# A change to a kernel

A Trainium2 kernel in raw Bass. Each change is traced through the code before it is run; then its result is given, and at the end why.

## The inputs

From the reference program:

~~~python
kernel_name = 'mk_gnn_resnorm_d4_gnn_r8_2f9f11'
~~~

The reference program's inputs, by name, type and shape:

~~~text
x: float32 [12500, 128]
src: int32 [200000]
dst: int32 [200000]
edge_attr_64: float32 [200000, 64]
edge_type_3: int32 [200000]
edge_weight: float32 [200000]
L0_gnn_bn1_gamma: float32 [128]
L0_gnn_bn1_beta: float32 [128]
L0_gnn_bn1_mean: float32 [128]
L0_gnn_bn1_var: float32 [128]
L0_gnn_W1: float32 [128, 128]
L0_gnn_b1: float32 [128]
L0_gnn_bn2_gamma: float32 [256]
L0_gnn_bn2_beta: float32 [256]
L0_gnn_bn2_mean: float32 [256]
L0_gnn_bn2_var: float32 [256]
L0_gnn_W2: float32 [256, 128]
L0_gnn_b2: float32 [128]
L1_gnn_We1: float32 [64, 128]
L1_gnn_be1: float32 [128]
L1_gnn_We2: float32 [128, 128]
L1_gnn_be2: float32 [128]
L1_gnn_Wt: float32 [1, 128]
L1_gnn_bt: float32 [128]
L1_gnn_Wn1: float32 [256, 128]
L1_gnn_bn1: float32 [128]
L1_gnn_Wn2: float32 [128, 128]
L1_gnn_bn2: float32 [128]
L2_gnn_W1: float32 [128, 128]
L2_gnn_b1: float32 [128]
L2_gnn_W2: float32 [128, 128]
L2_gnn_b2: float32 [128]
L3_gnn_Wq: float32 [128, 128]
L3_gnn_Wk: float32 [128, 128]
L3_gnn_Wv: float32 [128, 128]
L3_gnn_attn_lin: float32 [1, 4, 64]
L3_gnn_edge_embed_table: float32 [3, 128]
L3_gnn_Wout: float32 [128, 128]
L3_gnn_bout: float32 [128]
~~~

## The kernel

This version passes the check below. Parts that the changes do not touch are left out, as marked.

~~~python
import concourse.bass as bass
from concourse import mybir
from contextlib import ExitStack
F32, I32, BF16 = mybir.dt.float32, mybir.dt.int32, mybir.dt.bfloat16
ALU = mybir.AluOpType
ACT = mybir.ActivationFunctionType
AX = mybir.AxisListType
N, F, E = 12500, 128, 200000
H, HD, KINDS, EC = 4, 32, 3, 64
NP, NW, WB = 125, 100, 10
NPAIR = NW // (2 * WB)
TE = 128
FULL, REM = E // TE, E % TE
# ... lines 14 to 17 left out
CHT, CHR = FULL // TE, FULL % TE
BP, BC = 112, NT // 112
# ... lines 20 to 23 left out
BN_EPS, LN_EPS, DEN_EPS, MAX_FLOOR, FAR = 1e-3, 1e-5, 1e-10, -100.0, 2.0 ** 100
SLOPE = 0.2
RW = F + 2 * H
TW = F + H + KINDS * H
NACC = 99 * 128
AW = F + 4
NACCS = 4
CLEARS = 9
# ... lines 32 to 34 left out
        self.sem, self.base = sem, 0
    def at(self, n):
        return self.base + n
    def close(self, n):
        self.base += n
class Chain:
    def __init__(self, eng, count, per=0, i=0):
        self.eng, self.count, self.offset, self.n = eng, count, per * i if per else 0, 0
    def link(self, instruction):
        self.n += 1
        instruction.then_inc(self.count.sem, 1)
        self.eng.wait_ge(self.count.sem, self.count.base + self.n + self.offset)
# ... lines 47 to 50 left out
def build(nc, a, out, ctx):
    def sb(name, shape, dt=F32, at=ctx):
        return at.enter_context(nc.sbuf_tensor(name, shape, dt))
    def dram(name, shape):
        return nc.dram_tensor(name, shape, F32, kind="Internal").ap()
    def count(name):
        return Count(ctx.enter_context(nc.semaphore(name)))
    x_state = [dram(f"x_state{n}", [N, F]) for n in range(2)]
    table = [dram(f"table{n}", [N, F]) for n in range(2)]
    table3 = dram("table3", [N, TW])
    runs = dram("runs", [TE * NT, F])
    runs3 = dram("runs3", [TE * NT, RW])
# ... lines 63 to 68 left out
    acc = [dram(f"acc{k}", [NACC, AW]) for k in range(NACCS)]
    kd_edge = dram("kd_edge", [NCH * TE * TE + NP * TE, H])
    kd_rows = dram("kd_rows", [N, H])
    ident = sb("ident", [128, 128])
    iota_run = sb("iota_run", [128, 128])
    ones = sb("ones", [128, 128])
    kd_node = sb("kd_node", [NP, NW, H])
    zeros = sb("zeros", [128, 128])
    eps_ln = sb("eps_ln", [128, 1])
# ... lines 78 to 80 left out
    through = sb("through", [128, NT])
    last_row = sb("last_row", [BP, BC], I32)
    node_row = sb("node_row", [NP, NW + 2 * WB], I32)
    degree = sb("degree", [NP, NW])
    inv_count = sb("inv_count", [NP, NW])
    dinv = sb("dinv", [NP, NW])
# ... lines 87 to 91 left out
    row_buf = sb("row_buf", [NP, 2, WB], I32)
    ps = ctx.enter_context(nc.psum_tensor("ps", [128, 8 * 512], F32))
    def bank(n, k=1):
        return ps[:, n * 512:(n + k) * 512]
    loaded = [count(f"loaded{s}") for s in range(2)]
    stored = [count(f"stored{s}") for s in range(2)]
    tab_stored = [count(f"tab_stored{s}") for s in range(2)]
    gathered = [count(f"gathered{s}") for s in range(4)]
    idx_ready = [count(f"idx_ready{s}") for s in range(4)]
    onehot_ready = [count(f"onehot_ready{s}") for s in range(2)]
    sums_ready = [count(f"sums_ready{s}") for s in range(2)]
    evacuated = [count(f"evacuated{s}") for s in range(2)]
    scattered = [count(f"scattered{k}") for k in range(NACCS)]
# ... lines 105 to 110 stand in the diff
             "variance deviation normed normed_turned normed_turned_out table_product table_out "
# ... lines 112 to 118 stand in the diff
        t = sb("w_" + name, shape)
        mat[name] = t
        loads.append((t, src))
        return t
    loads = []
    for n in ("bn1_gamma", "bn1_beta", "bn1_mean", "bn1_var"):
        weight(n, [F, 1], a["L0_gnn_" + n].rearrange("(p o) -> p o", o=1))
    for n in ("bn2_gamma", "bn2_beta", "bn2_mean", "bn2_var"):
# ... lines 127 to 129 left out
    for n, key in (("b1_rows", "L0_gnn_b1"), ("b2_rows", "L0_gnn_b2"), ("nb1_rows", "L1_gnn_bn1"),
                   ("nb2_rows", "L1_gnn_bn2"), ("gcn_b2_rows", "L2_gnn_b2"), ("bout_rows", "L3_gnn_bout")):
# ... lines 132 to 149 left out
    bn2_scale, bn2_shift = sb("bn2_scale", [F, 2]), sb("bn2_shift", [F, 2])
    score_w = sb("score_w", [F, (2 + KINDS) * H])
# ... lines 152 to 174 left out
        def _(dve):
            nc.vector.memset(edge_i[:, 0, CHT:NCH, :], int(PAD_DST))
            nc.vector.memset(edge_i[:, 1:3, CHT:NCH, :], 0)
        @block.sync
        def _(sp):
            for t, s in loads:
                full = t[:, :] if len(t.shape) == 2 else t[:, :, :]
                sp.dma_start(full, s, allow_slow_non_contiguous=True).then_inc(setup_dma.sem, 16)
            setup_dma.close(16 * len(loads))
            sp.wait_ge(setup_dma.sem, setup_dma.at(0))
    with nc.Block() as block:
        @block.sync
        def _(sp):
            n = 0
            for k, key in enumerate(("dst", "src", "edge_type_3")):
                v = a[key]
                whole, rest = CHT * TE * TE, CHR * TE
# ... lines 192 to 201 left out
        def _(act):
            act.wait_ge(c["dve_setup"].sem, c["dve_setup"].at(2))
            nc.scalar.activation(bn1_scale[:, :], bn1_shift[:, :], ACT.Sqrt)
            nc.scalar.activation(bn2_scale[:, :], bn2_shift[:, :], ACT.Sqrt).then_inc(c["act_setup"].sem, 1)
# ... lines 206 to 233 left out
    with nc.Block() as block:
        @block.vector
        def _(dve):
# ... lines 237 to 253 left out
            for k in range(NCH):
                wide = min(TE, NT - k * TE)
# ... lines 256 to 259 left out
                                          ).then_inc(c["x_turned_out"].sem, 1)
            dve_chain.close(ch.n)
        @block.tensor
        def _(pe):
            pe.wait_ge(c["dve_setup"].sem, c["dve_setup"].at(1))
            for k in range(NCH):
                for j, s in enumerate((edge_f[:, 0, k, :], edge_f[:, 1, k, :], ranks[:, k, :])):
                    n = 3 * k + j
                    if n >= 8:
                        pe.wait_ge(c["x_turned_out"].sem, c["x_turned_out"].at(n - 7))
                    nc.tensor.transpose(bank(n % 8)[:, 0:128], s, ident[:, :]).then_inc(c["pe_setup"].sem, 1)
# ... lines 271 to 325 left out
        def _(sp):
            sp.wait_ge(c["pool_setup"].sem, c["pool_setup"].at(4))
            wide = NACC // 128 // CLEARS
            sp.dma_start(by_run.rearrange("(p a b) f -> p a (b f)", p=128, a=CLEARS),
                         blank[:, 0:wide * F].unsqueeze(1).to_broadcast([128, CLEARS, wide * F])).then_inc(setup_dma.sem, 16)
            setup_dma.close(16)
            sp.wait_ge(setup_dma.sem, setup_dma.at(0))
# ... lines 333 to 340 left out
                pe.wait_ge(c["x_turned_out"].sem, c["x_turned_out"].at(q + 1))
                nc.tensor.matmul(bank(4 + q)[:, 0:WIDE], pick[:, 1, :], rank_T[:, q * WIDE:(q + 1) * WIDE],
                                 start=True, stop=True).then_inc(c["normed_turned"].sem, 1)
# ... lines 344 to 356 left out
                        ins.then_inc(c["x_turned_out"].sem, 1)
            ins.then_inc(c["dve_setup"].sem, 1)
            dve.wait_ge(c["dve_setup"].sem, c["dve_setup"].at(1))
            dve.sem_inc(c["x_turned_out"].sem, 1)
            for q in range(4):
                dve.wait_ge(c["normed_turned"].sem, c["normed_turned"].at(q + 1))
# ... lines 363 to 407 left out
    before = sb("before", [NP, NP], at=work)
# ... lines 409 to 451 left out
            nc.vector.tensor_copy(held[:, :], tmp_n[:, NW - 1:NW]).then_inc(c["x_turned_out"].sem, 1)
            dve.wait_ge(c["x_turned"].sem, c["x_turned"].at(1))
# ... lines 454 to 471 left out
        def _(pe):
            pe.wait_ge(c["pool_setup"].sem, c["pool_setup"].at(1))
            pe.wait_ge(c["x_turned_out"].sem, c["x_turned_out"].at(1))
            nc.tensor.matmul(bank(0)[0:NP, 0:1], before[:, :], held[:, :], start=True, stop=True
                             ).then_inc(c["x_turned"].sem, 1)
# ... lines 477 to 492 left out
        def _(act):
            nc.scalar.activation(dinv[:, :], dinv[:, :], ACT.Sqrt)
# ... lines 495 to 502 left out
    def nodes(t):
        return t.rearrange("(p w) f -> p w f", p=NP)
    def rows(t, wide=F):
        return t[0:NP, :].unsqueeze(1).to_broadcast([NP, WB, wide])
    def by_window(t, i, s):
        return t[:, bass.ds(i * 2 * WB + s * WB, WB)].unsqueeze(2).to_broadcast([NP, WB, F])
    def node_phase(kind, x_in, x_out, tab_in, tab_out, pre_only=False):
        buf = ExitStack()
        wide = RW if kind == "L3" else F
        run_rows = runs3 if kind == "L3" else runs
        xb = sb(kind + "_xb", [NP, 2, WB, F], at=buf)
        agg = sb(kind + "_agg", [NP, 2, WB, wide], at=buf)
        own = sb(kind + "_own", [NP, 2, WB, F], at=buf)
        res = sb(kind + "_res", [NP, WB, F], at=buf)
        nx = sb(kind + "_nx", [NP, 2, WB, F], at=buf)
        stats = sb(kind + "_stats", [NP, WB, 6], at=buf)
        mv = sb(kind + "_mv", [NP, WB, 2], at=buf)
        std = sb(kind + "_std", [NP, WB], at=buf)
        turned = sb(kind + "_turned", [F, 2, WB, NP], at=buf)
        tw = TW if kind == "L2b" else F
        tab = sb(kind + "_tab", [NP, 2, WB, tw], at=buf)
        fac = sb(kind + "_fac", [NP, WB, 3 * H], at=buf) if kind == "L3" else None
        pT = bank(0, 3)[:, 0:WB * 128].rearrange("p (w n) -> p w n", w=WB)
        pM = bank(3, 3)[:, 0:WB * 128].rearrange("p (w n) -> p w n", w=WB)
        pS = bank(6, 1)[:, 0:WB * 20].rearrange("p (w n) -> p w n", w=WB)
        has_agg = kind not in ("pre", "L0")
        parts = sb(kind + "_parts", [NP, 2, NACCS, WB, AW], at=buf) if kind == "L0" else None
        has_x = kind != "L2a"
        has_own = kind in ("L2a", "L2b")
        has_norm = kind in ("L0", "L1", "L2b", "L3")
        has_table = kind != "L3"
        n_loads = 16 * (has_x + has_own + NACCS * (kind == "L0"))
        dve_per = 0
        def window(i, s):
            return bass.ds(i * 2 * WB + s * WB, WB)
        with nc.Block() as block:
# ... lines 539 to 551 left out
                        sp.wait_ge(c["normed"].sem, c["normed"].at(2 * i + s + 1))
                        sp.dma_start(nodes(x_out)[:, window(i, s), :], nx[:, s, :, :]).then_inc(stored[s].sem, 16)
                    if has_table and kind != "pre":
                        sp.wait_ge(c["table_out"].sem, c["table_out"].at(2 * i + s + 1))
# ... lines 556 to 561 left out
                        sp.wait_ge(c["batch_done"].sem, c["batch_done"].at(2 * i + s + 1))
# ... lines 563 to 576 left out
                            pool.wait_ge(c["table_out"].sem, c["table_out"].at(2 * i + s + 1))
# ... lines 578 to 599 left out
                def turn(source, s, ready, n, done):
                    pe.wait_ge(c[ready].sem, c[ready].at(n))
                    for j in range(WB):
                        ins = nc.tensor.transpose(pT[:, j, 0:NP], source[:, s, j, 0:F] if s is not None else source[:, j, 0:F],
                                                  ident[0:NP, 0:NP])
                    ins.then_inc(c[done].sem, 1)
# ... lines 606 to 613 left out
                                pe.wait_ge(c["x_turned_out"].sem, c["x_turned_out"].at(n + 1))
                            elif kind == "L1":
                                pe.wait_ge(c["normed_turned_out"].sem, c["normed_turned_out"].at(n))
# ... lines 617 to 620 left out
                            pe.wait_ge(c["agg_turned_out"].sem, c["agg_turned_out"].at(n + 1))
                        elif kind == "pre":
                            pe.wait_ge(c["x_turned_out"].sem, c["x_turned_out"].at(n + 1))
                        if kind in ("L0", "L1", "L3"):
                            if has_table:
                                pe.wait_ge(c["table_out"].sem, c["table_out"].at(n))
# ... lines 627 to 631 left out
                                    nc.tensor.matmul(pM[0:NP, j, :], turned[:, 0, j, :], m["W2"][:, 0, :], start=True, stop=False)
                                    ins = nc.tensor.matmul(pM[0:NP, j, :], turned[:, 1, j, :], m["W2"][:, 1, :], start=False, stop=True)
                                else:
                                    ins = nc.tensor.matmul(pM[0:NP, j, :], turned[:, 1, j, :], w[:, :], start=True, stop=True)
                            ins.then_inc(c["product"].sem, 1)
                        if has_norm and has_table:
                            turn(nx, s, "normed", n + 1, "normed_turned")
                            pe.wait_ge(c["normed_turned_out"].sem, c["normed_turned_out"].at(n + 1))
# ... lines 640 to 642 left out
                                pe.wait_ge(c["table_out"].sem, c["table_out"].at(n))
                            elif kind in ("L0", "L1"):
                                pe.wait_ge(c["product_out"].sem, c["product_out"].at(n + 1))
                            else:
                                pe.wait_ge(c["table_out"].sem, c["table_out"].at(n))
# ... lines 648 to 653 left out
                            ins.then_inc(c["table_product"].sem, 1)
            @block.scalar
            def _(act):
                with act.Fori(0, NPAIR) as i:
                    for s in range(2):
# ... lines 659 to 661 left out
                            act.wait_ge(c["x_turned"].sem, c["x_turned"].at(n + 1))
                            act.wait_ge(c["table_product"].sem, c["table_product"].at(n))
                            nc.scalar.activation(turned[:, 0, :, :], pT[:, :, 0:NP], ACT.Identity, bias=sh, scale=sc
                                                 ).then_inc(c["x_turned_out"].sem, 1)
                        if kind == "L3":
                            act.wait_ge(c["exponent"].sem, c["exponent"].at(n + 1))
                            nc.scalar.activation(fac[:, :, H:2 * H], fac[:, :, H:2 * H], ACT.Exp).then_inc(c["exponent_out"].sem, 1)
                        if kind not in ("pre", "L2b"):
                            act.wait_ge(c["agg_turned"].sem, c["agg_turned"].at(n + 1))
                            if kind == "L0":
                                nc.scalar.activation(turned[:, 1, :, :], pT[:, :, 0:NP], ACT.Identity, bias=bn2_shift[:, 1:2],
                                                     scale=bn2_scale[:, 1:2]).then_inc(c["agg_turned_out"].sem, 1)
                            elif kind == "L2a":
                                act.wait_ge(c["table_product"].sem, c["table_product"].at(n))
                                nc.scalar.activation(turned[:, 1, :, :], pT[:, :, 0:NP], ACT.Relu, bias=m["gcn_b1"][:, 0:1]
                                                     ).then_inc(c["agg_turned_out"].sem, 1)
                            elif kind in ("L1", "L3"):
                                nc.scalar.activation(turned[:, 1, :, :], pT[:, :, 0:NP], ACT.Copy
                                                     ).then_inc(c["agg_turned_out"].sem, 1)
                        if kind == "L0":
                            act.wait_ge(c["product_out"].sem, c["product_out"].at(n + 1))
                            nc.scalar.activation(res[:, :, :], res[:, :, :], ACT.Gelu).then_inc(c["activated"].sem, 1)
                        if kind == "L2b":
                            act.wait_ge(c["product_out"].sem, c["product_out"].at(n + 1))
# ... lines 686 to 698 left out
            def _(dve):
# ... lines 700 to 704 left out
                with dve.Fori(0, NPAIR) as i:
                    for s in range(2):
# ... lines 707 to 716 left out
                        if kind == "L0":
                            dve.wait_ge(loaded[s].sem, loaded[s].at(n_loads * (i + 1)))
                            dve.sem_inc(pause.sem, 1)
                            whole = parts[:, s, :, :, :].rearrange("p k w f -> p k (w f)")
# ... lines 721 to 754 left out
                        if kind == "L3":
                            top, f, den = fac[:, :, 0:H], fac[:, :, H:2 * H], fac[:, :, 2 * H:3 * H]
                            got_m, got_d = agg[:, s, :, F + H:F + 2 * H], agg[:, s, :, F:F + H]
# ... lines 758 to 764 left out
                            for j in range(WB):
                                hj = agg[:, s, j, 0:F].rearrange("p (h d) -> p h d", h=H)
# ... lines 767 to 788 left out
                        if has_table:
# ... lines 790 to 796 left out
                            if kind == "L0":
                                nc.vector.tensor_tensor(tab[:, s, :, :], pM[0:NP, :, :], rows(m["nb1_rows"]), ALU.add
                                                        ).then_inc(c["table_out"].sem, 1)
                            if kind in ("L1", "L2a"):
                                nc.vector.tensor_tensor(tab[:, s, :, :], pM[0:NP, :, :], by_window(dinv, i, s), ALU.mult
                                                        ).then_inc(c["table_out"].sem, 1)
                            if kind == "L2b":
                                nc.vector.tensor_copy(tab[:, s, :, 0:F], pM[0:NP, :, :])
                                nc.vector.tensor_copy(kd_node[:, window(i, s), :], pS[0:NP, :, (1 + KINDS) * H:(2 + KINDS) * H])
                                nc.vector.tensor_copy(tab[:, s, :, F:TW], pS[0:NP, :, 0:(1 + KINDS) * H]
                                                      ).then_inc(c["table_out"].sem, 1)
                        if has_agg:
                            ahead = bass.ds((i * 2 + 2) * WB + s * WB, WB)
                            nc.vector.tensor_copy(row_buf[:, s, :], node_row[:, ahead]).then_inc(idx_ready[s].sem, 1)
                        dve.sem_inc(c["batch_done"].sem, 1)
# ... lines 812 to 815 left out
        if has_agg or kind == "pre":
            for s in range(2):
                gathered[s].close(16 * WB * NPAIR)
                idx_ready[s].close(NPAIR + has_agg)
        for s in range(2):
            loaded[s].close(n_loads * NPAIR)
            stored[s].close(16 * NPAIR * has_norm)
            tab_stored[s].close(16 * NPAIR * (has_table and kind != "pre"))
        ran = ["batch_done"]
        ran += {"pre": ["x_turned", "x_turned_out", "residual"],
                "L0": ["x_turned", "x_turned_out", "agg_scaled", "agg_turned", "agg_turned_out", "product", "product_out", "activated"],
                "L1": ["agg_turned", "agg_turned_out", "product", "product_out"],
                "L2a": ["agg_scaled", "agg_turned", "agg_turned_out"],
                "L2b": ["product_out", "activated"],
                "L3": ["exponent", "exponent_out", "agg_scaled", "agg_turned", "agg_turned_out", "product", "residual"]}[kind]
        ran += ["variance", "deviation", "normed"] * has_norm + ["normed_turned", "normed_turned_out"] * (has_norm and has_table)
# ... lines 832 to 837 stand in the diff
    def edge_pass(name, tab_in):
        buf = ExitStack()
        got = sb(name + "_got", [TE, 2, HB, F], at=buf)
        onehot = sb(name + "_onehot", [TE, 2, HB, TE], at=buf)
        sums = sb(name + "_sums", [TE, 2, HB, F], at=buf)
        with nc.Block() as block:
            @block.gpsimd
            def _(pool):
                with pool.Fori(0, NPASS) as i:
                    for s in range(2):
                        pool.wait_ge(idx_ready[s].sem, idx_ready[s].at(i + 1))
                        pool.sem_inc(pause.sem, 1)
                        for t in range(HB):
                            nc.gpsimd.indirect_dma_start(got[:, s, t, :], None, tab_in, bass.IndirectOffsetOnAxis(
                                ap=idx_buf[:, s, t:t + 1], axis=0)).then_inc(gathered[s].sem, 16)
            @block.vector
            def _(dve):
                with dve.Fori(0, NPASS) as i:
                    for s in range(2):
                        dve.wait_ge(sums_ready[s].sem, sums_ready[s].at(4 * i))
                        dve.sem_inc(pause.sem, 1)
                        nc.vector.tensor_copy(idx_buf[:, s, :], src_T[:, halves(i, s)]).then_inc(idx_ready[s].sem, 1)
# ... lines 860 to 864 left out
                        ins.then_inc(onehot_ready[s].sem, 1)
            @block.tensor
            def _(pe):
                with pe.Fori(0, NPASS) as i:
                    for s in range(2):
                        pe.wait_ge(onehot_ready[s].sem, onehot_ready[s].at(i + 1))
                        pe.wait_ge(gathered[s].sem, gathered[s].at(16 * HB * (i + 1)))
# ... lines 872 to 888 left out
            def _(sp):
                with sp.Fori(0, NPASS) as i:
                    for s in range(2):
                        sp.wait_ge(evacuated[s].sem, evacuated[s].at(4 * (i + 1)))
                        sp.dma_start(run_view[:, halves(i, s), :], sums[:, s, :, :]).then_inc(stored[s].sem, 16)
                for s in range(2):
                    sp.wait_ge(stored[s].sem, stored[s].at(16 * NPASS))
# ... lines 896 to 940 left out
            def _(sp):
                with sp.Fori(0, NPASS) as i:
                    for s in range(2):
                        sp.wait_ge(sums_ready[s].sem, sums_ready[s].at(HB * i))
                        sp.sem_inc(pause.sem, 1)
                        source_load(sp, i, s)
                        tile_loads(sp, 0, i, s)
# ... lines 948 to 1080 left out
            def _(pool):
                for k in range(BC):
                    nc.gpsimd.indirect_dma_start(lasts[:, k, :], None, runs, bass.IndirectOffsetOnAxis(
                        ap=last_row[:, k:k + 1], axis=0)).then_inc(gathered[0].sem, 16)
            @block.sync
            def _(sp):
                sp.dma_start(firsts[:, :, :], first_rows).then_inc(loaded[0].sem, 16)
                sp.wait_ge(c["residual"].sem, c["residual"].at(1))
                sp.dma_start(first_rows, firsts[:, :, :]).then_inc(stored[0].sem, 16)
                sp.wait_ge(stored[0].sem, stored[0].at(16))
# ... lines 1091 to 1127 left out
    def wait(eng, semaphore, n):
        if not isinstance(n, int) or n > 0:
            eng.wait_ge(semaphore.sem, semaphore.at(n))
# ... lines 1131 to 1142 left out
            def _(dve):
                nc.vector.memset(time_f[:, CHT:NCH, :], 0.0)
# ... lines 1145 to 1411 left out
            def _(pool):
                nc.gpsimd.memset(blank[:, :], 0.0).then_inc(c["pool_setup"].sem, 1)
                nc.gpsimd.iota(spare[:, :], pattern=[[1, NW]], base=NCH * TE * TE, channel_multiplier=NW,
                               allow_small_or_imprecise_dtypes=True).then_inc(c["pool_setup"].sem, 1)
# ... lines 1416 to 1483 left out
            def _(sp):
                sp.dma_start(natural[:, :, :, :], kd_edge[0:NCH * TE * TE, :].rearrange("(c p e) h -> p c e h", p=128, e=TE)
                             ).then_inc(loaded[0].sem, 16)
# ... lines 1487 to 1521 left out
    def attention_pass(kd_T, kind_T):
        buf = ExitStack()
        HT = H * HB
# ... lines 1525 to 1642 left out
                def load(i, s):
                    for h in range(H):
                        sp.dma_start(mark[h * HB:(h + 1) * HB, s, :], starts_d[halves(i, s), :]).then_inc(loaded[s].sem, 16)
# ... lines 1646 to 1669 left out
    def attention_border():
# ... lines 1671 to 1691 left out
        done = c["x_turned_out"]
# ... lines 1693 to 1708 left out
            def _(sp):
                sp.dma_start(firsts[:, :, :], first_rows).then_inc(loaded[0].sem, 16)
                sp.wait_ge(loaded[0].sem, loaded[0].at(16))
# ... lines 1712 to 1716 left out
                def _(pe):
                    for first_bank, wide, f0, _ in pieces:
                        for k in range(BC):
                            ins = nc.tensor.transpose(bank(first_bank + k // 4)[0:wide, (k % 4) * BP:(k % 4 + 1) * BP],
                                                      lasts[:, k, f0:f0 + wide], ident[0:BP, 0:BP])
                        ins.then_inc(c["x_turned"].sem, 1)
                @block.vector
                def _(dve):
                    for n, (first_bank, wide, f0, dest) in enumerate(pieces):
                        dve.wait_ge(c["x_turned"].sem, c["x_turned"].at(n + 1))
                        nc.vector.memset(dest[:, 0:1], 0.0)
                        for k in range(4):
                            w = min(4 * BP, NT - k * 4 * BP)
                            nc.vector.tensor_copy(dest[:, 1 + k * 4 * BP:1 + k * 4 * BP + w], bank(first_bank + k)[0:wide, 0:w])
# ... lines 1731 to 1763 left out
            def _(act):
                act.wait_ge(c["exponent"].sem, c["exponent"].at(1))
                nc.scalar.activation(alpha[:, :], alpha[:, :], ACT.Exp)
                nc.scalar.activation(beta[:, :], beta[:, :], ACT.Exp).then_inc(c["exponent_out"].sem, 1)
            @block.tensor
            def _(pe):
                pe.wait_ge(c["normed"].sem, c["normed"].at(1))
                for k, s_ in enumerate((alpha, beta)):
                    for q in range(4):
                        nc.tensor.matmul(bank(4 * k + q)[:, 0:WIDE], head_of[:, :], s_[:, q * WIDE:(q + 1) * WIDE],
                                         start=True, stop=True).then_inc(c["product"].sem, 1)
        for k, n in (("exponent", 1), ("exponent_out", 1), ("normed", 1), ("product", 8)):
            c[k].close(n)
        with nc.Block() as block:
            @block.tensor
            def _(pe):
                for k in range(BC):
                    nc.tensor.transpose(bank(k // 4)[0:BP, (k % 4) * F:(k % 4 + 1) * F], carried[:, k * BP:(k + 1) * BP], ident[:, :])
                    nc.tensor.transpose(bank(4)[0:BP, k * H:(k + 1) * H], carried_d[:, k * BP:(k + 1) * BP], ident[0:H, 0:H])
                    ins = nc.tensor.transpose(bank(5)[0:BP, k * H:(k + 1) * H], carried_m[:, 1 + k * BP:1 + (k + 1) * BP], ident[0:H, 0:H])
                ins.then_inc(c["x_turned"].sem, 1)
            @block.vector
            def _(dve):
# ... lines 1787 to 1795 left out
                dve.wait_ge(c["exponent_out"].sem, c["exponent_out"].at(1))
# ... lines 1797 to 1800 left out
                for h in range(H):
                    part = slice(h * HD, (h + 1) * HD)
                    wide = lambda t: t[:, :, h:h + 1].to_broadcast([BP, BC, HD])
# ... lines 1804 to 1809 left out
            def _(act):
                act.wait_ge(c["exponent"].sem, c["exponent"].at(1))
                nc.scalar.activation(own_f[:, :, :], own_f[:, :, :], ACT.Exp)
                nc.scalar.activation(carry_f[:, :, :], carry_f[:, :, :], ACT.Exp).then_inc(c["exponent_out"].sem, 1)
            @block.sync
            def _(sp):
                sp.wait_ge(c["residual"].sem, c["residual"].at(1))
                sp.dma_start(first_rows, firsts[:, :, :]).then_inc(stored[0].sem, 16)
                sp.wait_ge(stored[0].sem, stored[0].at(16))
        stored[0].close(16)
        for k in ("x_turned", "exponent", "exponent_out", "residual"):
            c[k].close(1)
        buf.close()
    def show(x_dram):
        with nc.Block() as block:
            @block.sync
            def _(sp):
                sp.dma_start(nodes(out), nodes(x_dram)).then_inc(setup_dma.sem, 16)
                setup_dma.close(16)
# ... lines 1829 to 1840 stand in the diff
    border_pass("B2")
# ... lines 1842 to 1854 stand in the diff
        "L1_gnn_We1 L1_gnn_be1 L1_gnn_We2 L1_gnn_be2 L1_gnn_Wt L1_gnn_bt L1_gnn_Wn1 L1_gnn_bn1 L1_gnn_Wn2 L1_gnn_bn2 "
        "L2_gnn_W1 L2_gnn_b1 L2_gnn_W2 L2_gnn_b2 "
        "L3_gnn_Wq L3_gnn_Wk L3_gnn_Wv L3_gnn_attn_lin L3_gnn_edge_embed_table L3_gnn_Wout L3_gnn_bout").split()
def kernel(**inputs):
    import numpy as np
    import concourse.bacc as bacc
    from concourse.bass_utils import run_bass_kernel_spmd as run
    nc = bacc.Bacc("TRN2", target_bir_lowering=False, num_devices=1)
    arrays = {n: np.ascontiguousarray(inputs[n]) for n in _INS}
    aps = {n: nc.dram_tensor(n, v.shape, mybir.dt.from_np(v.dtype), kind="ExternalInput").ap() for n, v in arrays.items()}
    out = nc.dram_tensor("out", (N, F), F32, kind="ExternalOutput").ap()
    gnn_kernel(nc, aps, out)
    return run(nc, [arrays], core_ids=[0]).results[0]["out"]
~~~

## The check

Each version is built for the chip and then run in the instruction-level simulator with its race detector on. The run must end, and the outputs must be finite and agree with the reference within bounds. A version can fail by a data race, a semaphore race, a deadlock, NaN or inf, wrong values, a read of memory that it has not written, or a refusal by the build. The simulator fills memory that was never written with NaN and refuses most reads of bytes that still belong to an earlier tile.

## Change 1, to the kernel above

~~~diff
--- before.py
+++ after.py
@@ -105,6 +105,7 @@
     window_in = [count(f"window_in{s}") for s in range(2)]
     counts_ready, counts_out, scatter_idx = count("counts_ready"), count("counts_out"), count("scatter_idx")
     dve_chain, act_chain, pool_chain = count("dve_chain"), count("act_chain"), count("pool_chain")
+    stage_chains = count("update_chain"), count("norm_chain")
     pause = count("pause")
     setup_dma = count("setup_dma")
     names = ("agg_scaled x_turned x_turned_out agg_turned agg_turned_out product product_out residual "
@@ -112,7 +113,7 @@
              "ea_turned ea_out gate_ready gate_out hid_ready hid_out ef_ready ef_out z_ready z_out msg_out "
              "pe_setup act_setup dve_setup pool_setup batch_done activated exponent exponent_out").split()
     c = {n: count(n) for n in names}
-    every = [counts_ready, counts_out, scatter_idx, *idx_ready, *onehot_ready, *sums_ready, *evacuated, *c.values()]
+    every = [*stage_chains, counts_ready, counts_out, scatter_idx, *idx_ready, *onehot_ready, *sums_ready, *evacuated, *c.values()]
     mat = {}
     with_cols = {}
     def weight(name, shape, src, pieces=None):
@@ -832,6 +833,324 @@
         ran += ["table_product", "table_out"] * has_table
         for k in ran:
             c[k].close(n)
+    def node_layer(kind, x_in, x_out, tab_in, tab_out):
+        buf = ExitStack()
+        has_agg, has_own = kind != "L0", kind == "L2b"
+        has_product, has_table = kind != "L2b", kind != "L3"
+        wide = RW if kind == "L3" else F
+        run_rows = runs3 if kind == "L3" else runs
+        xb = sb(kind + "_xb", [NP, 2, WB, F], at=buf)
+        agg = sb(kind + "_agg", [NP, 2, WB, wide], at=buf)
+        own = sb(kind + "_own", [NP, 2, WB, F], at=buf) if has_own else None
+        res = sb(kind + "_res", [NP, 2, WB, F], at=buf)
+        nx = sb(kind + "_nx", [NP, 2, WB, F], at=buf)
+        stats = sb(kind + "_stats", [NP, WB, 6], at=buf)
+        mv = sb(kind + "_mv", [NP, WB, 2], at=buf)
+        std = sb(kind + "_std", [NP, WB], at=buf)
+        turned = sb(kind + "_turned", [F, 2, WB, NP], at=buf)
+        tab = sb(kind + "_tab", [NP, 2, WB, TW if kind == "L2b" else F], at=buf) if has_table else None
+        parts = sb(kind + "_parts", [NP, 2, NACCS, WB, AW], at=buf) if kind == "L0" else None
+        shared = sb(kind + "_shared", [NP, WB], at=buf)
+        fac = sb(kind + "_fac", [NP, WB, 3 * H], at=buf)
+        pT = bank(0, 3)[:, 0:WB * 128].rearrange("p (w n) -> p w n", w=WB)
+        pM = bank(3, 3)[:, 0:WB * 128].rearrange("p (w n) -> p w n", w=WB)
+        pS = bank(6, 1)[:, 0:WB * 20].rearrange("p (w n) -> p w n", w=WB)
+        n_loads = 16 * (1 + has_own)
+        LAST = NPAIR - 1
+        update_chain, norm_chain = stage_chains
+        per_update = {"L0": 3, "L1": 1, "L2b": 3, "L3": 5}[kind]
+        per_norm = {"L0": 3, "L1": 2, "L2b": 3, "L3": 2}[kind]
+        def window(i, s):
+            return bass.ds(i * 2 * WB + s * WB, WB)
+        def steps(eng, step):
+            step(0, 0, None, (0, 1))
+            step(0, 1, (0, 0), (1, 0))
+            with eng.Fori(1, LAST) as i:
+                step(i, 0, (i - 1, 1), (i, 1))
+                step(i, 1, (i, 0), (i + 1, 0))
+            step(LAST, 0, (LAST - 1, 1), (LAST, 1))
+            step(LAST, 1, (LAST, 0), None)
+        with nc.Block() as block:
+            @block.sync
+            def _(sp):
+                def load(i, s):
+                    sp.dma_start(xb[:, s, :, :], nodes(x_in)[:, window(i, s), :]).then_inc(loaded[s].sem, 16)
+                    if has_own:
+                        sp.dma_start(own[:, s, :, :], nodes(tab_in)[:, window(i, s), :]).then_inc(loaded[s].sem, 16)
+                def load_parts(i, s):
+                    for k in range(NACCS):
+                        sp.dma_start(parts[:, s, k, :, :], nodes(acc[k][0:N, :])[:, window(i, s), :]
+                                     ).then_inc(window_in[s].sem, 16)
+                def store_table(i, s):
+                    sp.wait_ge(c["table_out"].sem, c["table_out"].at(2 * i + s + 1))
+                    sp.dma_start(nodes(tab_out)[:, window(i, s), :], tab[:, s, :, :]).then_inc(tab_stored[s].sem, 16)
+                def step(i, s, before, after):
+                    n = 2 * i + s
+                    ends = isinstance(i, int) and i == LAST
+                    if kind == "L0" and not ends:
+                        sp.wait_ge(c["agg_scaled"].sem, c["agg_scaled"].at(n + 1))
+                        load_parts(i + 1, s)
+                    if before and has_table:
+                        store_table(*before)
+                    if not ends:
+                        sp.wait_ge(c["batch_done"].sem, c["batch_done"].at(n + 1))
+                        load(i + 1, s)
+                    sp.wait_ge(c["normed"].sem, c["normed"].at(n + 1))
+                    sp.dma_start(nodes(x_out)[:, window(i, s), :], nx[:, s, :, :]).then_inc(stored[s].sem, 16)
+                    if not after and has_table:
+                        store_table(i, s)
+                for s in range(2):
+                    load(0, s)
+                    if kind == "L0":
+                        load_parts(0, s)
+                steps(sp, step)
+                for s in range(2):
+                    sp.wait_ge(stored[s].sem, stored[s].at(16 * NPAIR))
+                    if has_table:
+                        sp.wait_ge(tab_stored[s].sem, tab_stored[s].at(16 * NPAIR))
+            if has_agg:
+                @block.gpsimd
+                def _(pool):
+                    with pool.Fori(0, NPAIR) as i:
+                        for s in range(2):
+                            pool.wait_ge(idx_ready[s].sem, idx_ready[s].at(i + 1))
+                            pool.sem_inc(pause.sem, 1)
+                            for j in range(WB):
+                                nc.gpsimd.indirect_dma_start(
+                                    agg[:, s, j, :], None, run_rows,
+                                    bass.IndirectOffsetOnAxis(ap=row_buf[:, s, j:j + 1], axis=0)
+                                ).then_inc(gathered[s].sem, 16)
+            @block.tensor
+            def _(pe):
+                def turn(source, s, done):
+                    for j in range(WB):
+                        ins = nc.tensor.transpose(pT[:, j, 0:NP], source[:, s, j, 0:F], ident[0:NP, 0:NP])
+                    ins.then_inc(c[done].sem, 1)
+                def update(i, s):
+                    n = 2 * i + s
+                    if kind == "L0":
+                        pe.wait_ge(loaded[s].sem, loaded[s].at(n_loads * (i + 1)))
+                        turn(xb, s, "x_turned")
+                        pe.wait_ge(c["x_turned_out"].sem, c["x_turned_out"].at(n + 1))
+                    if kind == "L1":
+                        pe.wait_ge(gathered[s].sem, gathered[s].at(16 * WB * (i + 1)))
+                    else:
+                        pe.wait_ge(c["agg_scaled"].sem, c["agg_scaled"].at(n + 1))
+                    pe.sem_inc(pause.sem, 1)
+                    turn(agg, s, "agg_turned")
+                    pe.wait_ge(c["agg_turned_out"].sem, c["agg_turned_out"].at(n + 1))
+                    wait(pe, c["product_out"], n)
+                    if has_table:
+                        wait(pe, c["table_out"], n - 1)
+                    pe.sem_inc(pause.sem, 1)
+                    w = {"L0": None, "L1": m["Wn2"], "L3": m["Wout"]}[kind]
+                    for j in range(WB):
+                        if kind == "L0":
+                            nc.tensor.matmul(pM[0:NP, j, :], turned[:, 0, j, :], m["W2"][:, 0, :], start=True, stop=False)
+                            ins = nc.tensor.matmul(pM[0:NP, j, :], turned[:, 1, j, :], m["W2"][:, 1, :], start=False, stop=True)
+                        else:
+                            ins = nc.tensor.matmul(pM[0:NP, j, :], turned[:, 1, j, :], w[:, :], start=True, stop=True)
+                    ins.then_inc(c["product"].sem, 1)
+                def table(i, s, after):
+                    n = 2 * i + s
+                    pe.wait_ge(c["normed"].sem, c["normed"].at(n + 1))
+                    pe.sem_inc(pause.sem, 1)
+                    turn(nx, s, "normed_turned")
+                    pe.wait_ge(c["normed_turned_out"].sem, c["normed_turned_out"].at(n + 1))
+                    if has_product:
+                        pe.wait_ge(c["product_out"].sem, c["product_out"].at(n + 2 if after else n + 1))
+                    else:
+                        wait(pe, c["table_out"], n)
+                    pe.sem_inc(pause.sem, 1)
+                    w = {"L0": m["Wn1"][:, 0, :], "L1": m["gcn_W1"][:, :], "L2b": m["Wv"][:, :]}[kind]
+                    for j in range(WB):
+                        ins = nc.tensor.matmul(pM[0:NP, j, :], turned[:, 0, j, :], w, start=True, stop=True)
+                        if kind == "L2b":
+                            ins = nc.tensor.matmul(pS[0:NP, j, :], turned[:, 0, j, :], score_w[:, :], start=True, stop=True)
+                    ins.then_inc(c["table_product"].sem, 1)
+                def step(i, s, before, after):
+                    if has_product and not before:
+                        update(i, s)
+                    if has_product and after:
+                        update(*after)
+                    if has_table:
+                        table(i, s, after)
+                steps(pe, step)
+            @block.scalar
+            def _(act):
+                def update(i, s):
+                    n = 2 * i + s
+                    if kind == "L3":
+                        act.wait_ge(c["exponent"].sem, c["exponent"].at(n + 1))
+                        nc.scalar.activation(fac[:, :, H:2 * H], fac[:, :, H:2 * H], ACT.Exp).then_inc(c["exponent_out"].sem, 1)
+                    if kind == "L0":
+                        act.wait_ge(c["x_turned"].sem, c["x_turned"].at(n + 1))
+                        nc.scalar.activation(turned[:, 0, :, :], pT[:, :, 0:NP], ACT.Identity, bias=bn2_shift[:, 0:1],
+                                             scale=bn2_scale[:, 0:1]).then_inc(c["x_turned_out"].sem, 1)
+                    act.wait_ge(c["agg_turned"].sem, c["agg_turned"].at(n + 1))
+                    if kind == "L0":
+                        nc.scalar.activation(turned[:, 1, :, :], pT[:, :, 0:NP], ACT.Identity, bias=bn2_shift[:, 1:2],
+                                             scale=bn2_scale[:, 1:2]).then_inc(c["agg_turned_out"].sem, 1)
+                    else:
+                        nc.scalar.activation(turned[:, 1, :, :], pT[:, :, 0:NP], ACT.Copy).then_inc(c["agg_turned_out"].sem, 1)
+                def step(i, s, before, after):
+                    n = 2 * i + s
+                    if has_product and not before:
+                        update(i, s)
+                    if kind in ("L0", "L2b"):
+                        act.wait_ge(c["product_out"].sem, c["product_out"].at(n + 1))
+                        nc.scalar.activation(res[:, s, :, :], res[:, s, :, :], ACT.Gelu if kind == "L0" else ACT.Relu
+                                             ).then_inc(c["activated"].sem, 1)
+                    if has_product and after:
+                        update(*after)
+                    act.wait_ge(c["variance"].sem, c["variance"].at(n + 1))
+                    nc.scalar.activation(std[:, :], mv[:, :, 1], ACT.Sqrt, bias=eps_ln[0:NP, :]).then_inc(c["deviation"].sem, 1)
+                    if has_table:
+                        act.wait_ge(c["normed_turned"].sem, c["normed_turned"].at(n + 1))
+                        nc.scalar.activation(turned[:, 0, :, :], pT[:, :, 0:NP], ACT.Copy).then_inc(c["normed_turned_out"].sem, 1)
+                steps(act, step)
+            @block.vector
+            def _(dve):
+                def next_rows(i, s):
+                    ahead = bass.ds((i * 2 + 2 + s) * WB, WB)
+                    nc.vector.tensor_copy(row_buf[:, s, :], node_row[:, ahead]).then_inc(idx_ready[s].sem, 1)
+                def update(i, s):
+                    n = 2 * i + s
+                    ch = Chain(dve, update_chain, per_update, n)
+                    wait(dve, c["normed"], n - 1)
+                    if has_agg:
+                        dve.wait_ge(gathered[s].sem, gathered[s].at(16 * WB * (i + 1)))
+                        dve.wait_ge(loaded[s].sem, loaded[s].at(n_loads * (i + 1)))
+                    else:
+                        dve.wait_ge(window_in[s].sem, window_in[s].at(16 * NACCS * (i + 1)))
+                    dve.sem_inc(pause.sem, 1)
+                    if kind == "L0":
+                        whole = parts[:, s, :, :, :].rearrange("p k w f -> p k (w f)")
+                        ch.link(nc.vector.tensor_tensor(whole[:, 0:2, :], whole[:, 0:2, :], whole[:, 2:4, :], ALU.add))
+                        ch.link(nc.vector.tensor_tensor(whole[:, 0, :], whole[:, 0, :], whole[:, 1, :], ALU.add))
+                        ch.link(nc.vector.tensor_scalar(shared[:, :], parts[:, s, 0, :, F], 1.0, None, ALU.max))
+                        nc.vector.reciprocal(shared[:, :], shared[:, :]).then_inc(c["exponent"].sem, 1)
+                        dve.wait_ge(c["exponent"].sem, c["exponent"].at(n + 1))
+                        nc.vector.tensor_tensor(agg[:, s, :, :], parts[:, s, 0, :, 0:F],
+                                                shared[:, :].unsqueeze(2).to_broadcast([NP, WB, F]), ALU.mult
+                                                ).then_inc(c["agg_scaled"].sem, 1)
+                    if kind == "L1":
+                        ch.link(nc.vector.tensor_tensor(res[:, s, :, :], by_window(degree, i, s), rows(m["nb2_rows"]), ALU.mult))
+                        nc.vector.scalar_tensor_tensor(res[:, s, :, :], xb[:, s, :, :], 2.0, res[:, s, :, :], ALU.mult, ALU.add
+                                                       ).then_inc(c["batch_done"].sem, 1)
+                    if kind == "L2b":
+                        ch.link(nc.vector.tensor_tensor(res[:, s, :, :], agg[:, s, :, :], own[:, s, :, :], ALU.add))
+                        next_rows(i, s)
+                        ch.link(nc.vector.tensor_tensor(res[:, s, :, :], res[:, s, :, :], by_window(dinv, i, s), ALU.mult))
+                        ch.link(nc.vector.tensor_tensor(res[:, s, :, :], res[:, s, :, :], rows(m["gcn_b2_rows"]), ALU.add))
+                        nc.vector.tensor_tensor(res[:, s, :, :], res[:, s, :, :], xb[:, s, :, :], ALU.add
+                                                ).then_inc(c["product_out"].sem, 1)
+                    if kind == "L3":
+                        top, f, den = fac[:, :, 0:H], fac[:, :, H:2 * H], fac[:, :, 2 * H:3 * H]
+                        got_m, got_d = agg[:, s, :, F + H:F + 2 * H], agg[:, s, :, F:F + H]
+                        ch.link(nc.vector.tensor_scalar(top, got_m, MAX_FLOOR, None, ALU.max))
+                        nc.vector.tensor_tensor(f, got_m, top, ALU.subtract).then_inc(c["exponent"].sem, 1)
+                        nc.vector.tensor_tensor(res[:, s, :, :], xb[:, s, :, :], rows(m["bout_rows"]), ALU.add
+                                                ).then_inc(c["batch_done"].sem, 1)
+                        dve.wait_ge(c["exponent_out"].sem, c["exponent_out"].at(n + 1))
+                        ch.link(nc.vector.tensor_tensor(den, got_d, f, ALU.mult))
+                        ch.link(nc.vector.tensor_scalar_add(den, den, DEN_EPS))
+                        ch.link(nc.vector.reciprocal(den, den))
+                        ch.link(nc.vector.tensor_tensor(f, f, den, ALU.mult))
+                        for j in range(WB):
+                            hj = agg[:, s, j, 0:F].rearrange("p (h d) -> p h d", h=H)
+                            ins = nc.vector.tensor_tensor(hj, hj, fac[:, j, H:2 * H].unsqueeze(2).to_broadcast([NP, H, HD]), ALU.mult)
+                        ins.then_inc(c["agg_scaled"].sem, 1)
+                    assert ch.n == per_update, (kind, ch.n)
+                def add_product(i, s):
+                    n = 2 * i + s
+                    dve.wait_ge(c["product"].sem, c["product"].at(n + 1))
+                    if kind == "L0":
+                        ins = nc.vector.tensor_tensor(res[:, s, :, :], pM[0:NP, :, :], rows(m["b2_rows"]), ALU.add)
+                    else:
+                        if kind == "L1":
+                            dve.wait_ge(c["batch_done"].sem, c["batch_done"].at(n + 1))
+                        dve.sem_inc(pause.sem, 1)
+                        ins = nc.vector.tensor_tensor(res[:, s, :, :], res[:, s, :, :], pM[0:NP, :, :], ALU.add)
+                    ins.then_inc(c["product_out"].sem, 1)
+                    dve.wait_ge(c["product_out"].sem, c["product_out"].at(n + 1))
+                    if has_agg:
+                        next_rows(i, s)
+                def norm(i, s):
+                    n = 2 * i + s
+                    ch = Chain(dve, norm_chain, per_norm, n)
+                    if kind in ("L0", "L2b"):
+                        dve.wait_ge(c["activated"].sem, c["activated"].at(n + 1))
+                        if kind == "L0":
+                            dve.wait_ge(loaded[s].sem, loaded[s].at(n_loads * (i + 1)))
+                        dve.sem_inc(pause.sem, 1)
+                        ch.link(nc.vector.tensor_tensor(res[:, s, :, :], res[:, s, :, :], xb[:, s, :, :], ALU.add))
+                        dve.sem_inc(c["batch_done"].sem, 1)
+                    for j in range(WB):
+                        ins = nc.vector.bn_stats(stats[:, j, :], res[:, s, j, :])
+                    ch.link(ins)
+                    dve.sem_inc(pause.sem, 1)
+                    for j in range(WB):
+                        ins = nc.vector.bn_aggr(mv[:, j, :], stats[:, j, :])
+                    ins.then_inc(c["variance"].sem, 1)
+                    dve.wait_ge(c["deviation"].sem, c["deviation"].at(n + 1))
+                    dve.wait_ge(stored[s].sem, stored[s].at(16 * i))
+                    ch.link(nc.vector.reciprocal(std[:, :], std[:, :]))
+                    for j in range(WB):
+                        ins = nc.vector.tensor_scalar(nx[:, s, j, :], res[:, s, j, :], mv[:, j, 0:1], std[:, j:j + 1],
+                                                      ALU.subtract, ALU.mult)
+                    ins.then_inc(c["normed"].sem, 1)
+                    assert ch.n == per_norm, (kind, ch.n)
+                def table(i, s):
+                    n = 2 * i + s
+                    dve.wait_ge(c["table_product"].sem, c["table_product"].at(n + 1))
+                    dve.wait_ge(tab_stored[s].sem, tab_stored[s].at(16 * i))
+                    if kind == "L0":
+                        ins = nc.vector.tensor_tensor(tab[:, s, :, :], pM[0:NP, :, :], rows(m["nb1_rows"]), ALU.add)
+                    if kind == "L1":
+                        ins = nc.vector.tensor_tensor(tab[:, s, :, :], pM[0:NP, :, :], by_window(dinv, i, s), ALU.mult)
+                    if kind == "L2b":
+                        dve.sem_inc(pause.sem, 1)
+                        nc.vector.tensor_copy(tab[:, s, :, 0:F], pM[0:NP, :, :])
+                        nc.vector.tensor_copy(kd_node[:, window(i, s), :], pS[0:NP, :, (1 + KINDS) * H:(2 + KINDS) * H])
+                        ins = nc.vector.tensor_copy(tab[:, s, :, F:TW], pS[0:NP, :, 0:(1 + KINDS) * H])
+                    ins.then_inc(c["table_out"].sem, 1)
+                def step(i, s, before, after):
+                    if not before:
+                        update(i, s)
+                    if has_product:
+                        add_product(i, s)
+                    if after:
+                        update(*after)
+                    if before and has_table:
+                        table(*before)
+                    norm(i, s)
+                    if not after and has_table:
+                        table(i, s)
+                if has_agg:
+                    for s in range(2):
+                        nc.vector.tensor_copy(row_buf[:, s, :], node_row[:, s * WB:(s + 1) * WB]).then_inc(idx_ready[s].sem, 1)
+                steps(dve, step)
+        buf.close()
+        n = 2 * NPAIR
+        for s in range(2):
+            if has_agg:
+                gathered[s].close(16 * WB * NPAIR)
+                idx_ready[s].close(NPAIR + 1)
+            else:
+                window_in[s].close(16 * NACCS * NPAIR)
+            loaded[s].close(n_loads * NPAIR)
+            stored[s].close(16 * NPAIR)
+            tab_stored[s].close(16 * NPAIR * has_table)
+        ran = ["batch_done", "variance", "deviation", "normed"]
+        ran += {"L0": ["x_turned", "x_turned_out", "agg_scaled", "activated", "exponent"], "L1": [], "L2b": ["activated"],
+                "L3": ["exponent", "exponent_out", "agg_scaled"]}[kind]
+        ran += ["agg_turned", "agg_turned_out", "product"] * has_product + ["product_out"]
+        ran += ["normed_turned", "normed_turned_out", "table_product", "table_out"] * has_table
+        for k in ran:
+            c[k].close(n)
+        update_chain.close(per_update * n)
+        norm_chain.close(per_norm * n)
     run_view = runs.rearrange("(r t) f -> r t f", t=NT)
     def halves(i, s):
         return bass.ds((2 * i + s) * HB, HB)
@@ -1829,12 +2148,12 @@
                 sp.wait_ge(setup_dma.sem, setup_dma.at(0))
     node_phase("pre", a["x"], None, None, None)
     scatter_pass()
-    node_phase("L0", a["x"], x_state[0], None, table[0])
+    node_layer("L0", a["x"], x_state[0], None, table[0])
     if STOP_AFTER == 1:
         return show(x_state[0])
     message_pass(table[0])
     border_pass("B1")
-    node_phase("L1", x_state[0], x_state[1], None, table[0])
+    node_layer("L1", x_state[0], x_state[1], None, table[0])
     if STOP_AFTER == 2:
         return show(x_state[1])
     edge_pass("E2", table[0])
@@ -1842,13 +2161,13 @@
     node_phase("L2a", None, None, table[0], table[1])
     edge_pass("E3", table[1])
     border_pass("B3")
-    node_phase("L2b", x_state[1], x_state[0], table[1], table3)
+    node_layer("L2b", x_state[1], x_state[0], table[1], table3)
     if STOP_AFTER == 3:
         return show(x_state[0])
     attention_pass(*attention_setup())
     att.close()
     attention_border()
-    node_phase("L3", x_state[0], out, None, None)
+    node_layer("L3", x_state[0], out, None, None)
 _INS = ("x src dst edge_attr_64 edge_type_3 edge_weight "
         "L0_gnn_bn1_gamma L0_gnn_bn1_beta L0_gnn_bn1_mean L0_gnn_bn1_var L0_gnn_W1 L0_gnn_b1 "
         "L0_gnn_bn2_gamma L0_gnn_bn2_beta L0_gnn_bn2_mean L0_gnn_bn2_var L0_gnn_W2 L0_gnn_b2 "
~~~

### Trace

1. The diff by hunk.
 - It adds `stage_chains` (`update_chain`, `norm_chain`) and puts them in `every`.
 - It adds `node_layer`: buffers xb, agg, own, res (now two slots), nx, stats, mv, std, turned, tab, parts, shared, fac; PSUM pT in banks 0-2, pM in 3-5, pS in 6; a peeled loop `steps`; streams for SP, Pool, PE, ACT and DVE; and the closes.
 - It swaps the calls for L0, L1, L2b and L3; "pre" and L2a keep `node_phase`.

2. Loop shape. NPAIR = 100/20 = 5, so LAST = 4. With n = 2i+s, steps 0 and 1 are peeled, `Fori(1, LAST)` gives i = 1..3 (n = 2..7), and steps 8 and 9 are peeled. Does `before`/`after` stay n-1/n+1? (i-1,1), (i,1), (i,0), (i+1,0) are those; the loop's last `after` is (4,0), which step 8 then takes as its own. Each window is updated and normed once. `wait` is a later local of `build`, defined before the calls. It skips integer counts of zero or less, and register counts start at i = 1.

3. Chains. L0 update links three times, L1 once, L2b three times; L3 links top, then den, den, reciprocal, f, five in all. Norm links add, stats, reciprocal (3) in L0 and L2b, and 2 in L1 and L3. The constants match. Update(n+1) is issued before norm(n): do the counts mix? Each stage has its own semaphore and offset `per * n`, so both rise in program order on DVE alone. The closes of per*10 agree.

4. pM on PE. Order: update(0), update(1), table(0), update(2), table(1), and so on. Update(n) waits `product_out` >= n and `table_out` >= n-1. For n = 2 the previous writer is table(0), read out when table_out = 1: covered. Table(n) waits product_out n+2, the readout of update(n+1). At n = 9 the previous writer is table(8), yet the wait is product_out 10. Is table(8) read out? Table(9) first waits `normed` 10, and DVE step 9 runs `table(*before)` ahead of `norm`. The Trainium skill's PSUM page gives VectorE a strict FIFO queue, so normed 10 comes after that readout. In L0 the start=False matmul follows its start=True partner directly, so no other start clears the bank's bits between the pair.

5. pT and turned. Every `turn` is followed on PE by a wait for ACT's copy out (x_turned_out, agg_turned_out, normed_turned_out) before pT is written again. ACT writes turned[:,1] for n+1 after agg_turned n+2, raised by a transpose behind product n's matmuls on PE; matmuls complete in program order. turned[:,0] is guarded by x_turned or normed_turned in the same manner. The removed ACT wait on table_product is thereby replaced. ACT reads banks 0-2 and DVE banks 3-6, with no shared bank.

6. Deadlock, L0, middle step n. DVE: add_product(n) needs product n+1, given by PE in step n-1, which wanted agg_scaled n+1, product_out n and table_out n-1, all from DVE step n-1 or earlier. DVE update(n+1) needs window_in, loaded by SP step n-1 after agg_scaled n. DVE table(n-1) needs table_product n; PE has product_out n+1 from the add just made. ACT: product_out n+1, Gelu, update(n+1) with PE's two turns, then variance. PE does those turns before waiting table_out n for the matmul, so ACT gets free. Norm(n) gets its deviation. SP: agg_scaled n+1, store_table(n-1), batch_done n+1, load, normed n+1. No cycle. At the ends, step 0 has no table and step 9 no update; SP stores table 9 after normed 10.

7. Deadlock, L3. DVE update(n+1) blocks on exponent_out n+2. ACT reaches it after deviation n, whose variance DVE gave in step n-1. Closed. In L2b, PE table(n) wants normed n+1 and table_out n, while DVE table(n-1) precedes norm(n) and needs only normed n. It closes too.

8. res. Update(n+2) or add_product(n+2) writes res[s], which norm(n) read; update(n+2) waits `normed` >= n+1. L1: the first product is linked, scalar_tensor_tensor raises batch_done, and add_product waits batch_done. L3: the residual write has no link of its own, but later chain waits are met by younger DVE instructions, so FIFO has it finished. L2b: product_out, ACT Relu, activated.

9. nx and tab. Before norm(n) writes nx[s], `stored[s]` >= 16*i covers the SP read. PE's transposes of nx from n-2: DVE table(n-1) waited table_product n, later than those. tab[s] waits tab_stored 16*i, and window i-1's store makes it exactly 16*i. std and mv: the next variance and reciprocal follow the old tensor_scalars behind waits on younger DVE instructions (the linked bn_stats), and ACT is held by variance.

10. agg, row_buf, xb, parts. The next gather starts after `next_rows`, which follows product_out n+1, so PE has read agg; in L2b it follows the linked read of agg and own. row_buf is rewritten after gathered[s] full 160*(i+1). The last column is (8+2+1)*10+10 = 120 = NW+2*WB. xb is reloaded after batch_done: the read's own increment in L1 and L3, after the linked add in L0 and L2b. PE's turn of xb precedes that through product. parts is reloaded after agg_scaled, the last read. L0 norm also waits loaded itself.

11. Single `shared` and `fac`. Update(n+1) rewrites them after add_product(n) or the previous stage. In L3, product n+1 implies agg_scaled n+1, so the ten multiplies are finished. ACT's Exp sits between exponent and exponent_out. L0's reciprocal is awaited through exponent.

12. DMA counts. loaded: 16, or 32 in L2b, five times per slot. window_in: 64 five times, with one window in flight per slot because agg_scaled gates the next. Full counts are awaited, as a completion semaphore requires. Closes: exponent is in L0's list, agg_scaled is absent for L1 and L2b, and product_out is in all four. Other uses of window_in are left out.

13. Arithmetic and space. L0 is gelu(product+b2)+x. L1 is 2x + degree*nb2 + product. L2b adds xb before Relu and again after; the old expressions for this stand in lines left out, so equality is not visible there. L3 is x+bout+product. Space for L0: own's 10240 bytes go and res grows by 5120, so it shrinks. L2b is about 72 KB, below L0's old 108 KB or so. Operands start at partition 0, and no DVE op takes two PSUM inputs.

14. Forecast. Nothing found stays open. The riskiest access is PE's table(9) overwriting pM after table(8); `pe.wait_ge(c["normed"]...)` closes it, as DVE reads table(8) before norm(9). The residual doubts are the unseen old arithmetic and window_in's other users. The version should pass.

Verdict before the run: it passes the check (chance of passing: 83 in 100).

### Result

The version passed the check.

## Why change 1 passed

A near version failed with a data race:

~~~text
PsumBankConflict: PSUM bank conflict (core 0): PE WRITE(ps) and the earlier DVE READ(ps) both use PSUM bank 3, partitions 0-31, and nothing orders them: the earlier instruction is DVE instruction #7943 and engine PE is only synchronized with DVE instructions through #7940.
Prior Instruction I-7223 : DVE TensorTensor out=[dt.float32@L1_res_set:[[2560, 125], [1, 1280]]] in=[dt.float32@L1_res_set:[[2560, 125], [1, 1280]], dt.float32@ps_set+1536:[[4096, 125], [1, 1280]]] op=AluOpType.add  update:S[product_out]++1
[cut]
~~~

From that version to this one:

~~~diff
--- before.py
+++ after.py
@@ -940,8 +940,7 @@
                     turn(agg, s, "agg_turned")
                     pe.wait_ge(c["agg_turned_out"].sem, c["agg_turned_out"].at(n + 1))
+                    wait(pe, c["product_out"], n)
                     if has_table:
                         wait(pe, c["table_out"], n - 1)
-                    else:
-                        wait(pe, c["product_out"], n)
                     pe.sem_inc(pause.sem, 1)
                     w = {"L0": None, "L1": m["Wn2"], "L3": m["Wout"]}[kind]
~~~

In L1 the tightest place is PE's `update(1)`. Its matmuls overwrite `pM`, banks 3 to 5, straight after `update(0)`, while DVE's `add_product(0)` may still be reading it. L1's update waits only for `gathered`, and ACT's `Copy` waits only for `agg_turned`, so neither orders that read. `wait(pe, c["table_out"], n - 1)` is given 0 and emits nothing. Only `wait(pe, c["product_out"], n)`, which asks for 1, orders the pair.

The near version kept that wait in the `else` branch, for kinds without a table. Its message names the DVE add on `L1_res` reading bank 3 with `update:S[product_out]++1`, against a PE write. The printed access has no offset, so slot 0 and window 0 are likely.

For later n, `table_out` n-1 would suffice: DVE's step n-1 runs `add_product(n-1)`, then `update(n)`, then `table(n-2)`. L0 is also covered at n = 1, because `agg_scaled` 2 follows `add_product(0)` on DVE.

The skill's PSUM page states the rule, by bank and quadrant: two engines may not access the same one at once. The message confirms the checker applies it. By that page the chip raises PSUM_COLLISION and may return wrong data.

The trace in hindsight. The forecast was right. Step 4 decided it with "Update(n) waits `product_out` >= n and `table_out` >= n-1", which includes the line the near version lacked for L1. It then worked n = 2 and n = 9, but not n = 1, where the `table_out` wait vanishes and `product_out` stands alone. The closing step named the table(9) overwrite as riskiest, a different place. The pass settles, for the simulator, step 13's doubt about the old arithmetic and step 12's doubt about other users of `window_in`; both rested on left-out lines.

To carry over. When a loop is software-pipelined over one PSUM buffer with several readers, work the first reuse of the buffer for each kind, and check which wait remains once those with a count of zero are skipped.
